# A change to a kernel

A Trainium2 kernel in raw Bass for eight cores. Each change is traced through the code before it is run; then its result is given, and at the end why.

## The inputs

From the reference program:

~~~python
kernel_name = 'mk_conv_preact_d1_conv_nchw128_79d41f'
_drawn_inputs = setup_inputs
def setup_inputs(seed: int = 0):
    np.random.seed(seed)
    _w = jnp.asarray
    def _rec_inputs():
        import jax
        import jax.numpy as jnp
        _gk = jax.random.key(seed)
        x = -8.268e-05 + 0.9999 * jax.random.normal(jax.random.fold_in(_gk, 1), (8, 128, 224, 224), jnp.float32)
        return x
    x = _rec_inputs()
    def _L0_conv_setup():
        import jax, jax.numpy as jnp
        import numpy as np
        WS = 7
        NUM_HEADS = 4
        key = jax.random.key(seed)
        k1, k2, k3 = jax.random.split(key, 3)
        B, C, H, W = (8, 128, 224, 224)
        x = jax.random.normal(k1, (B, C, H, W), dtype=jnp.float32)
        w_qkv = jax.random.normal(k2, (3 * C, C), dtype=jnp.float32) * C ** (-0.5)
        w_proj = jax.random.normal(k3, (C, C), dtype=jnp.float32) * C ** (-0.5)
        return {'x': x, 'w_qkv': w_qkv, 'w_proj': w_proj}
    _L0_conv_all = _L0_conv_setup()
    _L0_conv_in = {k: v for k, v in _L0_conv_all.items() if k in ('w_qkv', 'w_proj', )}
    del _L0_conv_all
    return {
        "x": x,
        "L0_conv_w_qkv": _L0_conv_in["w_qkv"],
        "L0_conv_w_proj": _L0_conv_in["w_proj"],
    }
def setup_inputs(seed=0):
    import zlib
    import numpy as np
    out = dict(_drawn_inputs(seed))
    spreads = {}
    factors = {}
    for name, (base, spread) in spreads.items():
        noise = np.random.default_rng([zlib.crc32(name.encode()), seed]).standard_normal(out[name].shape)
        drawn = base * np.exp(spread * noise) if base else spread * noise
        out[name] = jnp.asarray(drawn.astype(out[name].dtype))
    for name, factor in factors.items():
        out[name] = (out[name] * factor).astype(out[name].dtype)
    return out
~~~

## The kernel

This version passes the check below.

~~~python
import concourse.bass as bass
from concourse import mybir
from contextlib import ExitStack
FP32 = mybir.dt.float32
FP32R = mybir.dt.float32r
ALU = mybir.AluOpType
ACT = mybir.ActivationFunctionType
AX = mybir.AxisListType
WS = 7
N = WS * WS
NH = 4
GROUPS = 32
EPS = 1e-5
def window_attention_groupnorm_kernel(nc, x, w_qkv_t, w_proj_t, group_mean, out):
    P, PIXELS = x.shape
    C = P
    HD = C // NH
    SCALE = HD ** -0.5
    OCT = 8
    TOK = OCT * N
    UNIT = 2 * OCT
    UTOK = UNIT * N
    NUNIT = PIXELS // UTOK
    PAIRS = UNIT // 2
    PN = PAIRS * N
    HALF = P // 2
    UPS = 2
    STRIP = UPS * UTOK
    STRIPS = PIXELS // STRIP
    SLOTS = STRIPS // 2
    PIECES = STRIP // TOK
    COUNTS = PIXELS // TOK
    SLACK = HALF - N + 1
    BANK = 512
    ATTS, VALS = 4, 5
    assert NUNIT * UTOK == PIXELS and STRIPS * STRIP == PIXELS and STRIPS == 2 * SLOTS
    WARM_COUNT, WARM_COEF = 14, 12
    DEV, SPREAD, GROUP_STEPS = 1, 2, 4
    COEF_STEPS = 2
    ctx = ExitStack()
    with ctx:
        def sb(name, shape, dtype=FP32):
            return ctx.enter_context(nc.sbuf_tensor(name, shape, dtype))
        def pb(name, shape):
            return ctx.enter_context(nc.psum_tensor(name, shape, FP32))
        def sem(name):
            return ctx.enter_context(nc.semaphore(name))
        w_qkv = sb("w_qkv", [P, 3 * C])
        w_proj = sb("w_proj", [P, C])
        w_high = sb("w_high", [P, 2, C], FP32R)
        w_low = sb("w_low", [P, 2, C], FP32R)
        group = sb("group", [P, P])
        bn = sb("bn", [P, COUNTS, 6])
        mv = sb("mv", [P, 2])
        minus_mean = sb("minus_mean", [P, 1])
        dev = sb("dev", [P, 1])
        spread = sb("spread", [P, 1])
        gvar = sb("gvar", [P, 1])
        minus_half = sb("minus_half", [P, 1])
        coef = sb("coef", [P, 2])
        pixels = sb("pixels", [P, SLOTS, STRIP])
        xn = sb("xn", [P, 2, UNIT, HALF])
        xn_high = sb("xn_high", [P, 2, UTOK], FP32R)
        xn_low = sb("xn_low", [P, 2, UTOK], FP32R)
        keys = sb("keys", [P, 2, UTOK + SLACK])
        queries = sb("queries", [P, 2, UTOK])
        values = sb("values", [P, VALS, PAIRS, C])
        att = sb("att", [P, ATTS, NH, PN])
        smax = sb("smax", [P, PN])
        half = sb("half", [P, 2, PN])
        den = sb("den", [P, 2, PN])
        rden = sb("rden", [P, 2, PN])
        att_out = sb("att_out", [P, 2, PAIRS, 2, N])
        ps_s = pb("ps_scores", [P, NH, BANK])
        ps_o = pb("ps_out", [P, 2, BANK])
        ps_even = pb("ps_even", [P, BANK])
        ps_odd = pb("ps_odd", [P, BANK])
        GCOL = BANK - 1
        s_w = sem("weights_loaded")
        s_pad = sem("pads_set")
        s_x = [sem(f"strip_loaded{i}") for i in range(SLOTS)]
        s_piece = [sem(f"last_counted_octet_loaded{i}") for i in range(PIECES)]
        s_st = [sem(f"strip_stored{i}") for i in range(SLOTS)]
        s_bn = sem("strip_counted")
        s_mv = sem("channel_stats_ready")
        s_gm = sem("group_mean_in_psum")
        s_c = sem("group_steps_done")
        s_gv = sem("group_var_in_psum")
        s_cp = sem("coef_steps_done")
        s_wh = sem("weights_high_ready")
        s_wl = sem("weights_low_ready")
        s_xn = sem("unit_normalised")
        s_xh = sem("unit_high_ready")
        s_xl = sem("unit_low_ready")
        s_q_ps = sem("octet_q_in_psum")
        s_k_ps = sem("octet_k_in_psum")
        s_v_ps = sem("octet_v_in_psum")
        s_q = sem("octet_q_copied")
        s_k = sem("octet_k_copied")
        s_v = sem("octet_v_copied")
        s_s = sem("scores_in_psum")
        s_max = sem("max_ready")
        s_sub = sem("max_subtracted")
        s_e = sem("exp_ready")
        s_half = sem("half_sums_ready")
        s_den = sem("denominator_ready")
        s_r = sem("reciprocal_ready")
        s_att = sem("attention_ready")
        s_o_ps = sem("attended_in_psum")
        s_o = sem("attended_copied")
        s_p = sem("projected")
        s_res = sem("residual_added")
        def need(eng, semaphore, value):
            if value > 0:
                eng.wait_ge(semaphore, value)
        def plain(ap):
            return ap.bitcast(FP32)
        def octet_pixels(g):
            return pixels[:, g // PIECES % SLOTS, g % PIECES * TOK:(g % PIECES + 1) * TOK]
        def unit_pixels(u):
            return pixels[:, u // UPS % SLOTS, u % UPS * UTOK:(u % UPS + 1) * UTOK]
        def by_window(ap):
            return ap.rearrange("p (w n) -> p w n", n=N)
        def unit_tokens(u):
            return xn[:, u % 2, :, 0:N]
        counted = list(range(SLOTS, STRIPS)) + list(range(SLOTS))
        def loads_before(s):
            return (2 if s < SLOTS else 3) - (s % SLOTS == counted[-1])
        def steps(stages):
            offsets = [offset for _, offset in stages]
            for t in range(-max(offsets), NUNIT - min(offsets)):
                for stage, offset in stages:
                    if 0 <= t + offset < NUNIT:
                        stage(t + offset)
        block = ctx.enter_context(nc.Block())
        @block.sync
        def _(sp):
            def load(s):
                sp.dma_start(pixels[:, s % SLOTS, :],
                             x[:, s * STRIP:(s + 1) * STRIP]).then_inc(s_x[s % SLOTS], 16)
            for n, s in enumerate(counted[:-1]):
                need(sp, s_bn, n - SLOTS + 1)
                load(s)
                if n == 1:
                    sp.dma_start(w_qkv[:, :], w_qkv_t).then_inc(s_w, 16)
                    sp.dma_start(w_proj[:, :], w_proj_t).then_inc(s_w, 16)
                    sp.dma_start(group[:, :], group_mean).then_inc(s_w, 16)
            sp.wait_ge(s_bn, SLOTS)
            for o in range(PIECES):
                g = counted[-1] * PIECES + o
                sp.dma_start(octet_pixels(g), x[:, g * TOK:(g + 1) * TOK]).then_inc(s_piece[o], 16)
            for s in range(STRIPS - 1):
                sp.wait_ge(s_res, (s + 1) * UPS)
                sp.dma_start(out[:, s * STRIP:(s + 1) * STRIP],
                             pixels[:, s % SLOTS, :]).then_inc(s_st[s % SLOTS], 16)
                if 0 < s <= SLOTS:
                    sp.wait_ge(s_st[s - 1], 16)
                    load(s - 1 + SLOTS)
            for u in range(NUNIT - UPS, NUNIT):
                sp.wait_ge(s_res, u + 1)
                sp.dma_start(out[:, u * UTOK:(u + 1) * UTOK],
                             unit_pixels(u)).then_inc(s_st[SLOTS - 1], 16)
            for slot in range(SLOTS):
                sp.wait_ge(s_st[slot], 16 * (1 + (UPS if slot == SLOTS - 1 else 1)))
        @block.gpsimd
        def _(pool):
            pool.memset(xn[:, :, :, N:], 0.0).then_inc(s_pad, 1)
            pool.memset(keys[:, :, UTOK:], 0.0).then_inc(s_pad, 1)
            pool.memset(minus_half[:, :], -0.5).then_inc(s_pad, 1)
            pool.wait_ge(s_pad, 3)
            pool.wait_ge(s_c, GROUP_STEPS)
            pool.tensor_tensor(coef[:, 0:1], gvar[:, :], minus_half[:, :], ALU.pow).then_inc(s_cp, 1)
            pool.wait_ge(s_cp, 1)
            pool.tensor_tensor(coef[:, 1:2], minus_mean[:, :], coef[:, 0:1],
                               ALU.mult).then_inc(s_cp, 1)
            def low_part(u):
                if u == 0:
                    return
                pool.wait_ge(s_xl, u)
                pool.wait_ge(s_xn, u + 1)
                pool.wait_ge(s_xh, u + 1)
                need(pool, s_k_ps, 2 * (u - 1))
                pool.tensor_tensor(by_window(xn_low[:, u % 2, :]), unit_tokens(u),
                                   by_window(plain(xn_high[:, u % 2, :])),
                                   ALU.subtract).then_inc(s_xl, 1)
            def sum_halves(u):
                a = att[:, u % ATTS, :, :]
                pool.wait_ge(s_e, u + 1)
                need(pool, s_den, u)
                pool.tensor_tensor(half[:, :, :], a[:, 0:2, :], a[:, 2:4, :],
                                   ALU.add).then_inc(s_half, 1)
            def sum_heads(u):
                pool.wait_ge(s_half, u + 1)
                need(pool, s_r, u - 1)
                pool.tensor_tensor(den[:, u % 2, :], half[:, 0, :], half[:, 1, :],
                                   ALU.add).then_inc(s_den, 1)
            def normalise_attention(u):
                a = att[:, u % ATTS, :, :]
                pool.wait_ge(s_r, u + 1)
                pool.tensor_tensor(a, a, rden[:, u % 2, :].unsqueeze(1).broadcast_to([P, NH, PN]),
                                   ALU.mult).then_inc(s_att, 1)
            steps([(sum_halves, 0), (low_part, 3), (sum_heads, 0), (normalise_attention, -1)])
        @block.scalar
        def _(act):
            act.wait_ge(s_w, 48)
            act.activation(w_high[:, :, :].rearrange("p a c -> p (a c)"), w_qkv[:, 0:2 * C],
                           ACT.Copy).then_inc(s_wh, 1)
            act.wait_ge(s_cp, COEF_STEPS)
            def loaded(u):
                s = u // UPS
                act.wait_ge(s_x[s % SLOTS], 16 * loads_before(s))
            def normalise(u):
                if u == 0:
                    return
                loaded(u)
                act.wait_ge(s_xn, u)
                need(act, s_v_ps, 2 * (u - 1))
                act.activation(unit_tokens(u), by_window(unit_pixels(u)), ACT.Identity,
                               scale=coef[:, 0:1], bias=coef[:, 1:2]).then_inc(s_xn, 1)
            def high_part(u):
                loaded(u)
                need(act, s_k_ps, 2 * (u - 1))
                act.activation(xn_high[:, u % 2, :], unit_pixels(u), ACT.Identity,
                               scale=coef[:, 0:1], bias=coef[:, 1:2]).then_inc(s_xh, 1)
            def copy_q(u, o, ps):
                act.wait_ge(s_q_ps, 2 * u + o + 1)
                need(act, s_s, u - 1)
                act.activation(queries[:, u % 2, o * TOK:(o + 1) * TOK], ps[:, 0:TOK],
                               ACT.Copy).then_inc(s_q, 1)
            def copy_k(u, o, ps):
                act.wait_ge(s_k_ps, 2 * u + o + 1)
                need(act, s_s, u - 1)
                act.activation(keys[:, u % 2, o * TOK:(o + 1) * TOK], ps[:, 0:TOK],
                               ACT.Copy).then_inc(s_k, 1)
            def copy_v(u, o, ps):
                act.wait_ge(s_v_ps, 2 * u + o + 1)
                need(act, s_o_ps, u - VALS + 1)
                act.activation(values[:, u % VALS, o * PAIRS // 2:(o + 1) * PAIRS // 2, :],
                               ps[:, :].rearrange("p (a c) -> p a c", c=C), ACT.Copy).then_inc(s_v, 1)
            def copy_first_q(u):
                copy_q(u, 0, ps_even)
            def copy_first_k(u):
                copy_k(u, 0, ps_odd)
            def copy_first_v(u):
                copy_v(u, 0, ps_even)
            def copy_second_q(u):
                copy_q(u, 1, ps_odd)
            def copy_second_k(u):
                copy_k(u, 1, ps_even)
            def copy_second_v(u):
                copy_v(u, 1, ps_odd)
            def exp(u):
                a = att[:, u % ATTS, :, :]
                act.wait_ge(s_sub, u + 1)
                act.activation(a, a, ACT.Exp, scale=-SCALE).then_inc(s_e, 1)
            def copy_attended(u):
                act.wait_ge(s_o_ps, u + 1)
                need(act, s_p, u - 1)
                act.activation(att_out[:, u % 2, :, :, :].rearrange("p a j n -> p j a n"),
                               ps_o[:, :, 0:PN].rearrange("p j (a n) -> p j a n", n=N),
                               ACT.Copy).then_inc(s_o, 1)
            steps([(normalise, 1), (copy_first_v, 0), (copy_second_q, 0), (copy_attended, -4),
                   (copy_second_k, 0), (high_part, 2), (copy_second_v, 0), (exp, -1),
                   (copy_first_q, 1), (copy_first_k, 1)])
        @block.tensor
        def _(pe):
            def keep_warm(matmuls):
                for _ in range(matmuls):
                    pe.matmul(ps_odd[:, 0:2 * C], w_high[:, 0, :],
                              w_high[:, :, :].rearrange("p a c -> p (a c)"), start=True, stop=True)
            pe.wait_ge(s_wl, 1)
            pe.wait_ge(s_bn, STRIPS - 2)
            keep_warm(WARM_COUNT)
            pe.wait_ge(s_w, 48)
            pe.wait_ge(s_mv, 1)
            pe.matmul(ps_even[:, GCOL:GCOL + 1], group[:, :], mv[:, 0:1], start=True,
                      stop=True).then_inc(s_gm, 1)
            pe.wait_ge(s_c, SPREAD)
            pe.matmul(ps_even[:, GCOL:GCOL + 1], group[:, :], spread[:, :], start=True,
                      stop=True).then_inc(s_gv, 1)
            pe.wait_ge(s_pad, 3)
            keep_warm(WARM_COEF)
            pe.wait_ge(s_c, GROUP_STEPS)
            def three_passes(ps, w, u, o):
                high = xn_high[:, u % 2, o * TOK:(o + 1) * TOK]
                low = xn_low[:, u % 2, o * TOK:(o + 1) * TOK]
                pe.matmul(ps[:, 0:TOK], w_high[:, w, :], high, start=True, stop=False)
                pe.matmul(ps[:, 0:TOK], w_high[:, w, :], low, start=False, stop=False)
                return pe.matmul(ps[:, 0:TOK], w_low[:, w, :], high, start=False, stop=True)
            def project_v(u, o, ps):
                for a in range(PAIRS // 2):
                    w = o * OCT + 2 * a
                    mm = pe.matmul(ps[:, a * C:(a + 1) * C],
                                   xn[:, u % 2, w:w + 2, :].rearrange("p j n -> p (j n)"),
                                   w_qkv[:, 2 * C:3 * C], start=True, stop=True)
                return mm
            def first_q(u):
                pe.wait_ge(s_xl, u + 1)
                need(pe, s_k, 2 * u)
                three_passes(ps_even, 0, u, 0).then_inc(s_q_ps, 1)
            def first_k(u):
                need(pe, s_v, 2 * u)
                three_passes(ps_odd, 1, u, 0).then_inc(s_k_ps, 1)
            def first_v(u):
                pe.wait_ge(s_q, 2 * u + 1)
                project_v(u, 0, ps_even).then_inc(s_v_ps, 1)
            def second_q(u):
                pe.wait_ge(s_k, 2 * u + 1)
                three_passes(ps_odd, 0, u, 1).then_inc(s_q_ps, 1)
            def second_k(u):
                pe.wait_ge(s_v, 2 * u + 1)
                three_passes(ps_even, 1, u, 1).then_inc(s_k_ps, 1)
            def second_v(u):
                pe.wait_ge(s_q, 2 * u + 2)
                project_v(u, 1, ps_odd).then_inc(s_v_ps, 1)
            def scores(u):
                pe.wait_ge(s_q, 2 * u + 2)
                pe.wait_ge(s_k, 2 * u + 2)
                need(pe, s_sub, u)
                for a in range(PAIRS):
                    for j in range(2):
                        t = (2 * a + j) * N
                        for h in range(NH):
                            rows = slice(h * HD, (h + 1) * HD)
                            mm = pe.matmul(ps_s[j * HALF:(j + 1) * HALF, h, a * N:(a + 1) * N],
                                           keys[rows, u % 2, t:t + HALF],
                                           queries[rows, u % 2, t:t + N], start=True, stop=True)
                mm.then_inc(s_s, 1)
            def attend(u):
                pe.wait_ge(s_att, u + 1)
                pe.wait_ge(s_v, 2 * u + 2)
                need(pe, s_res, u)
                for a in range(PAIRS):
                    for j in range(2):
                        rows = slice(j * HALF, j * HALF + N)
                        for h in range(NH):
                            mm = pe.matmul(ps_o[h * HD:(h + 1) * HD, j, a * N:(a + 1) * N],
                                           values[rows, u % VALS, a, h * HD:(h + 1) * HD],
                                           att[rows, u % ATTS, h, a * N:(a + 1) * N],
                                           start=True, stop=True)
                mm.then_inc(s_o_ps, 1)
            def project(u):
                pe.wait_ge(s_o, u + 1)
                tokens = att_out[:, u % 2, :, :, :].rearrange("p a j n -> p (a j n)")
                for o in range(2):
                    mm = pe.matmul(ps_o[:, o, 0:TOK], w_proj[:, :],
                                   tokens[:, o * TOK:(o + 1) * TOK], start=True, stop=True)
                mm.then_inc(s_p, 1)
            steps([(first_q, 1), (scores, 0), (first_k, 1), (first_v, 1), (second_q, 1), (attend, -3),
                   (second_k, 1), (second_v, 1), (project, -3)])
        @block.vector
        def _(dve):
            dve.wait_ge(s_wh, 1)
            dve.tensor_tensor(w_low[:, :, :].rearrange("p a c -> p (a c)"), w_qkv[:, 0:2 * C],
                              plain(w_high[:, :, :]).rearrange("p a c -> p (a c)"),
                              ALU.subtract).then_inc(s_wl, 1)
            dve.wait_ge(s_pad, 3)
            for n, s in enumerate(counted):
                if n < STRIPS - 1:
                    dve.wait_ge(s_x[s % SLOTS], 16 * (n // SLOTS + 1))
                for o in range(PIECES):
                    if n == STRIPS - 1:
                        dve.wait_ge(s_piece[o], 16)
                    ins = dve.bn_stats(bn[:, n * PIECES + o, :], octet_pixels(s * PIECES + o))
                ins.then_inc(s_bn, 1)
            dve.wait_ge(s_bn, STRIPS)
            dve.bn_aggr(mv[:, :], bn[:, :, :].rearrange("p a t -> p (a t)")).then_inc(s_mv, 1)
            dve.wait_ge(s_mv, 1)
            dve.wait_ge(s_gm, 1)
            dve.tensor_tensor(dev[:, :], mv[:, 0:1], ps_even[:, GCOL:GCOL + 1],
                              ALU.subtract).then_inc(s_c, 1)
            dve.wait_ge(s_c, DEV)
            dve.scalar_tensor_tensor(spread[:, :], dev[:, :], dev[:, :], mv[:, 1:2], ALU.mult,
                                     ALU.add).then_inc(s_c, 1)
            dve.tensor_tensor(minus_mean[:, :], dev[:, :], mv[:, 0:1], ALU.subtract).then_inc(s_c, 1)
            dve.wait_ge(s_gv, 1)
            dve.tensor_scalar(gvar[:, :], ps_even[:, GCOL:GCOL + 1], EPS, None, ALU.add).then_inc(s_c, 1)
            dve.wait_ge(s_cp, COEF_STEPS)
            dve.tensor_scalar(unit_tokens(0), by_window(unit_pixels(0)), coef[:, 0:1], coef[:, 1:2],
                              ALU.mult, ALU.add).then_inc(s_xn, 1)
            dve.wait_ge(s_xn, 1)
            dve.wait_ge(s_xh, 1)
            dve.tensor_tensor(by_window(xn_low[:, 0, :]), unit_tokens(0),
                              by_window(plain(xn_high[:, 0, :])), ALU.subtract).then_inc(s_xl, 1)
            def max_of_heads(u):
                dve.wait_ge(s_s, u + 1)
                need(dve, s_sub, u)
                dve.tensor_reduce(smax[:, :], ps_s[:, :, 0:PN].rearrange("p h n -> p n h"), AX.X,
                                  ALU.max).then_inc(s_max, 1)
            def subtract_max(u):
                dve.wait_ge(s_max, u + 1)
                need(dve, s_o_ps, u - ATTS + 1)
                dve.tensor_tensor(att[:, u % ATTS, :, :],
                                  smax[:, :].unsqueeze(1).broadcast_to([P, NH, PN]),
                                  ps_s[:, :, 0:PN], ALU.subtract).then_inc(s_sub, 1)
            def reciprocal(u):
                dve.wait_ge(s_den, u + 1)
                need(dve, s_att, u - 1)
                dve.reciprocal(rden[:, u % 2, :], den[:, u % 2, :]).then_inc(s_r, 1)
            def add_residual(u):
                dve.wait_ge(s_p, u + 1)
                px = unit_pixels(u).rearrange("p (o t) -> p o t", o=2)
                dve.tensor_tensor(px, ps_o[:, :, 0:TOK], px, ALU.add).then_inc(s_res, 1)
            steps([(reciprocal, -2), (max_of_heads, 0), (subtract_max, 0), (add_residual, -3)])
def kernel(x, L0_conv_w_qkv, L0_conv_w_proj):
    import numpy as np
    import concourse.bacc as bacc
    from concourse.bass_utils import run_bass_kernel_spmd
    x = np.asarray(x)
    B, C, H, W = x.shape
    windows = x.reshape(B, C, H // WS, WS, W // WS, WS).transpose(0, 1, 2, 4, 3, 5)
    windows = np.ascontiguousarray(windows).reshape(B, C, H * W)
    size = C // GROUPS
    shared = {
        "w_qkv_t": np.ascontiguousarray(np.asarray(L0_conv_w_qkv).T),
        "w_proj_t": np.ascontiguousarray(np.asarray(L0_conv_w_proj).T),
        "group_mean": np.kron(np.eye(GROUPS, dtype=np.float32),
                              np.full((size, size), 1.0 / size, np.float32)),
    }
    maps = [{"x": windows[b], **shared} for b in range(B)]
    nc = bacc.Bacc("TRN2", target_bir_lowering=False, num_devices=B)
    args = [nc.dram_tensor(n, a.shape, FP32, kind="ExternalInput").ap() for n, a in maps[0].items()]
    out = nc.dram_tensor("out", windows.shape[1:], FP32, kind="ExternalOutput").ap()
    window_attention_groupnorm_kernel(nc, *args, out)
    r = run_bass_kernel_spmd(nc, maps, core_ids=list(range(B)))
    y = np.stack([r.results[b]["out"] for b in range(B)])
    y = y.reshape(B, C, H // WS, W // WS, WS, WS).transpose(0, 1, 2, 4, 3, 5)
    return np.ascontiguousarray(y).reshape(B, C, H, W)
~~~

## The check

Each version is built for the chip and then run in the instruction-level simulator with its race detector on. The run must end, and the outputs must be finite and agree with the reference within bounds. A version can fail by a data race, a semaphore race, a deadlock, NaN or inf, wrong values, a read of memory that it has not written, or a refusal by the build. The simulator fills memory that was never written with NaN and refuses most reads of bytes that still belong to an earlier tile.

## Change 1, to the kernel above

~~~diff
--- before.py
+++ after.py
@@ -32,7 +32,8 @@
     COUNTS = PIXELS // TOK
     SLACK = HALF - N + 1
     BANK = 512
-    ATTS, VALS = 4, 5
+    RING = 2
+    EXPS = 4
     assert NUNIT * UTOK == PIXELS and STRIPS * STRIP == PIXELS and STRIPS == 2 * SLOTS
     WARM_COUNT, WARM_COEF = 14, 12
     DEV, SPREAD, GROUP_STEPS = 1, 2, 4
@@ -49,6 +50,7 @@
         w_proj = sb("w_proj", [P, C])
         w_high = sb("w_high", [P, 2, C], FP32R)
         w_low = sb("w_low", [P, 2, C], FP32R)
+        bias = sb("bias", [P, 2])
         group = sb("group", [P, P])
         bn = sb("bn", [P, COUNTS, 6])
         mv = sb("mv", [P, 2])
@@ -64,8 +66,9 @@
         xn_low = sb("xn_low", [P, 2, UTOK], FP32R)
         keys = sb("keys", [P, 2, UTOK + SLACK])
         queries = sb("queries", [P, 2, UTOK])
-        values = sb("values", [P, VALS, PAIRS, C])
-        att = sb("att", [P, ATTS, NH, PN])
+        values = sb("values", [P, RING, PAIRS, C])
+        expd = sb("expd", [P, EXPS, NH, PN])
+        att = sb("att", [P, RING, NH, PN])
         smax = sb("smax", [P, PN])
         half = sb("half", [P, 2, PN])
         den = sb("den", [P, 2, PN])
@@ -89,15 +92,12 @@
         s_cp = sem("coef_steps_done")
         s_wh = sem("weights_high_ready")
         s_wl = sem("weights_low_ready")
-        s_xn = sem("unit_normalised")
+        s_bias_ps = sem("bias_in_psum")
+        s_bias = sem("bias_copied")
         s_xh = sem("unit_high_ready")
-        s_xl = sem("unit_low_ready")
+        s_k_ps = sem("octet_k_in_psum")
         s_q_ps = sem("octet_q_in_psum")
-        s_k_ps = sem("octet_k_in_psum")
         s_v_ps = sem("octet_v_in_psum")
-        s_q = sem("octet_q_copied")
-        s_k = sem("octet_k_copied")
-        s_v = sem("octet_v_copied")
         s_s = sem("scores_in_psum")
         s_max = sem("max_ready")
         s_sub = sem("max_subtracted")
@@ -105,10 +105,15 @@
         s_half = sem("half_sums_ready")
         s_den = sem("denominator_ready")
         s_r = sem("reciprocal_ready")
+        s_o_ps = sem("attended_in_psum")
+        s_p = sem("projected")
+        s_low = sem("unit_low_ready")
+        s_xn = sem("unit_normalised")
+        s_even = sem("even_bank_copied")
+        s_odd = sem("odd_bank_copied")
+        s_free = sem("scores_used")
         s_att = sem("attention_ready")
-        s_o_ps = sem("attended_in_psum")
         s_o = sem("attended_copied")
-        s_p = sem("projected")
         s_res = sem("residual_added")
         def need(eng, semaphore, value):
             if value > 0:
@@ -150,14 +155,16 @@
                 g = counted[-1] * PIECES + o
                 sp.dma_start(octet_pixels(g), x[:, g * TOK:(g + 1) * TOK]).then_inc(s_piece[o], 16)
             for s in range(STRIPS - 1):
-                sp.wait_ge(s_res, (s + 1) * UPS)
+                sp.wait_ge(s_o_ps, (s + 1) * UPS + 1)
                 sp.dma_start(out[:, s * STRIP:(s + 1) * STRIP],
                              pixels[:, s % SLOTS, :]).then_inc(s_st[s % SLOTS], 16)
                 if 0 < s <= SLOTS:
                     sp.wait_ge(s_st[s - 1], 16)
                     load(s - 1 + SLOTS)
             for u in range(NUNIT - UPS, NUNIT):
-                sp.wait_ge(s_res, u + 1)
+                sp.wait_ge(s_o_ps, min(u + 2, NUNIT))
+                if u == NUNIT - 1:
+                    sp.wait_ge(s_res, 1)
                 sp.dma_start(out[:, u * UTOK:(u + 1) * UTOK],
                              unit_pixels(u)).then_inc(s_st[SLOTS - 1], 16)
             for slot in range(SLOTS):
@@ -168,23 +175,19 @@
             pool.memset(keys[:, :, UTOK:], 0.0).then_inc(s_pad, 1)
             pool.memset(minus_half[:, :], -0.5).then_inc(s_pad, 1)
             pool.wait_ge(s_pad, 3)
+            def low_part(u):
+                pool.wait_ge(s_xh, u + 1)
+                pool.tensor_tensor(xn_low[:, u % RING, :], unit_pixels(u), plain(xn_high[:, u % RING, :]),
+                                   ALU.subtract).then_inc(s_low, 1)
+            for u in range(RING):
+                low_part(u)
             pool.wait_ge(s_c, GROUP_STEPS)
             pool.tensor_tensor(coef[:, 0:1], gvar[:, :], minus_half[:, :], ALU.pow).then_inc(s_cp, 1)
             pool.wait_ge(s_cp, 1)
             pool.tensor_tensor(coef[:, 1:2], minus_mean[:, :], coef[:, 0:1],
                                ALU.mult).then_inc(s_cp, 1)
-            def low_part(u):
-                if u == 0:
-                    return
-                pool.wait_ge(s_xl, u)
-                pool.wait_ge(s_xn, u + 1)
-                pool.wait_ge(s_xh, u + 1)
-                need(pool, s_k_ps, 2 * (u - 1))
-                pool.tensor_tensor(by_window(xn_low[:, u % 2, :]), unit_tokens(u),
-                                   by_window(plain(xn_high[:, u % 2, :])),
-                                   ALU.subtract).then_inc(s_xl, 1)
             def sum_halves(u):
-                a = att[:, u % ATTS, :, :]
+                a = expd[:, u % EXPS, :, :]
                 pool.wait_ge(s_e, u + 1)
                 need(pool, s_den, u)
                 pool.tensor_tensor(half[:, :, :], a[:, 0:2, :], a[:, 2:4, :],
@@ -195,62 +198,70 @@
                 pool.tensor_tensor(den[:, u % 2, :], half[:, 0, :], half[:, 1, :],
                                    ALU.add).then_inc(s_den, 1)
             def normalise_attention(u):
-                a = att[:, u % ATTS, :, :]
                 pool.wait_ge(s_r, u + 1)
-                pool.tensor_tensor(a, a, rden[:, u % 2, :].unsqueeze(1).broadcast_to([P, NH, PN]),
+                need(pool, s_o_ps, u - RING + 1)
+                pool.tensor_tensor(att[:, u % RING, :, :], expd[:, u % EXPS, :, :],
+                                   rden[:, u % 2, :].unsqueeze(1).broadcast_to([P, NH, PN]),
                                    ALU.mult).then_inc(s_att, 1)
-            steps([(sum_halves, 0), (low_part, 3), (sum_heads, 0), (normalise_attention, -1)])
+            def next_low_part(u):
+                if u >= RING:
+                    low_part(u)
+            steps([(normalise_attention, -2), (next_low_part, 3), (sum_halves, 0), (sum_heads, 0)])
         @block.scalar
         def _(act):
-            act.wait_ge(s_w, 48)
-            act.activation(w_high[:, :, :].rearrange("p a c -> p (a c)"), w_qkv[:, 0:2 * C],
-                           ACT.Copy).then_inc(s_wh, 1)
-            act.wait_ge(s_cp, COEF_STEPS)
             def loaded(u):
                 s = u // UPS
                 act.wait_ge(s_x[s % SLOTS], 16 * loads_before(s))
+            def high_part(u):
+                loaded(u)
+                need(act, s_k_ps, 2 * (u - RING + 1))
+                act.activation(xn_high[:, u % RING, :], unit_pixels(u), ACT.Copy).then_inc(s_xh, 1)
+            for u in range(RING):
+                high_part(u)
+            act.wait_ge(s_w, 48)
+            act.wait_ge(s_cp, 1)
+            act.activation(w_high[:, :, :].rearrange("p a c -> p (a c)"), w_qkv[:, 0:2 * C],
+                           ACT.Copy, scale=coef[:, 0:1]).then_inc(s_wh, 1)
+            act.wait_ge(s_cp, COEF_STEPS)
+            act.wait_ge(s_bias, 1)
+            def next_high_part(u):
+                if u >= RING:
+                    high_part(u)
             def normalise(u):
-                if u == 0:
-                    return
                 loaded(u)
-                act.wait_ge(s_xn, u)
-                need(act, s_v_ps, 2 * (u - 1))
+                need(act, s_v_ps, 2 * (u - RING + 1))
                 act.activation(unit_tokens(u), by_window(unit_pixels(u)), ACT.Identity,
                                scale=coef[:, 0:1], bias=coef[:, 1:2]).then_inc(s_xn, 1)
-            def high_part(u):
-                loaded(u)
-                need(act, s_k_ps, 2 * (u - 1))
-                act.activation(xn_high[:, u % 2, :], unit_pixels(u), ACT.Identity,
-                               scale=coef[:, 0:1], bias=coef[:, 1:2]).then_inc(s_xh, 1)
-            def copy_q(u, o, ps):
+            def copy_q(u, o, ps, copied):
                 act.wait_ge(s_q_ps, 2 * u + o + 1)
-                need(act, s_s, u - 1)
-                act.activation(queries[:, u % 2, o * TOK:(o + 1) * TOK], ps[:, 0:TOK],
-                               ACT.Copy).then_inc(s_q, 1)
-            def copy_k(u, o, ps):
+                need(act, s_s, u - RING + 1)
+                act.activation(queries[:, u % RING, o * TOK:(o + 1) * TOK], ps[:, 0:TOK],
+                               ACT.Identity, bias=bias[:, 0:1]).then_inc(copied, 1)
+            def copy_k(u, o, ps, copied):
                 act.wait_ge(s_k_ps, 2 * u + o + 1)
-                need(act, s_s, u - 1)
-                act.activation(keys[:, u % 2, o * TOK:(o + 1) * TOK], ps[:, 0:TOK],
-                               ACT.Copy).then_inc(s_k, 1)
-            def copy_v(u, o, ps):
+                need(act, s_s, u - RING + 1)
+                act.activation(keys[:, u % RING, o * TOK:(o + 1) * TOK], ps[:, 0:TOK],
+                               ACT.Identity, bias=bias[:, 1:2]).then_inc(copied, 1)
+            def copy_v(u, o, ps, copied):
                 act.wait_ge(s_v_ps, 2 * u + o + 1)
-                need(act, s_o_ps, u - VALS + 1)
-                act.activation(values[:, u % VALS, o * PAIRS // 2:(o + 1) * PAIRS // 2, :],
-                               ps[:, :].rearrange("p (a c) -> p a c", c=C), ACT.Copy).then_inc(s_v, 1)
+                need(act, s_o_ps, u - RING + 1)
+                act.activation(values[:, u % RING, o * PAIRS // 2:(o + 1) * PAIRS // 2, :],
+                               ps[:, :].rearrange("p (a c) -> p a c", c=C),
+                               ACT.Copy).then_inc(copied, 1)
+            def copy_first_k(u):
+                copy_k(u, 0, ps_even, s_even)
             def copy_first_q(u):
-                copy_q(u, 0, ps_even)
-            def copy_first_k(u):
-                copy_k(u, 0, ps_odd)
+                copy_q(u, 0, ps_odd, s_odd)
+            def copy_second_q(u):
+                copy_q(u, 1, ps_even, s_even)
             def copy_first_v(u):
-                copy_v(u, 0, ps_even)
-            def copy_second_q(u):
-                copy_q(u, 1, ps_odd)
+                copy_v(u, 0, ps_odd, s_odd)
+            def copy_second_v(u):
+                copy_v(u, 1, ps_even, s_even)
             def copy_second_k(u):
-                copy_k(u, 1, ps_even)
-            def copy_second_v(u):
-                copy_v(u, 1, ps_odd)
+                copy_k(u, 1, ps_odd, s_odd)
             def exp(u):
-                a = att[:, u % ATTS, :, :]
+                a = expd[:, u % EXPS, :, :]
                 act.wait_ge(s_sub, u + 1)
                 act.activation(a, a, ACT.Exp, scale=-SCALE).then_inc(s_e, 1)
             def copy_attended(u):
@@ -259,16 +270,16 @@
                 act.activation(att_out[:, u % 2, :, :, :].rearrange("p a j n -> p j a n"),
                                ps_o[:, :, 0:PN].rearrange("p j (a n) -> p j a n", n=N),
                                ACT.Copy).then_inc(s_o, 1)
-            steps([(normalise, 1), (copy_first_v, 0), (copy_second_q, 0), (copy_attended, -4),
-                   (copy_second_k, 0), (high_part, 2), (copy_second_v, 0), (exp, -1),
-                   (copy_first_q, 1), (copy_first_k, 1)])
+            steps([(copy_attended, -4), (copy_second_k, 0), (copy_second_v, -3), (copy_first_k, 1),
+                   (next_high_part, 2), (copy_first_q, 1), (exp, -1), (copy_second_q, 1),
+                   (copy_first_v, -2), (normalise, -1)])
         @block.tensor
         def _(pe):
             def keep_warm(matmuls):
                 for _ in range(matmuls):
-                    pe.matmul(ps_odd[:, 0:2 * C], w_high[:, 0, :],
-                              w_high[:, :, :].rearrange("p a c -> p (a c)"), start=True, stop=True)
-            pe.wait_ge(s_wl, 1)
+                    pe.matmul(ps_odd[:, 0:2 * C], xn_high[:, 0, 0:C], xn_high[:, 0, 0:2 * C],
+                              start=True, stop=True)
+            pe.wait_ge(s_xh, 1)
             pe.wait_ge(s_bn, STRIPS - 2)
             keep_warm(WARM_COUNT)
             pe.wait_ge(s_w, 48)
@@ -280,10 +291,16 @@
                       stop=True).then_inc(s_gv, 1)
             pe.wait_ge(s_pad, 3)
             keep_warm(WARM_COEF)
-            pe.wait_ge(s_c, GROUP_STEPS)
+            pe.wait_ge(s_cp, COEF_STEPS)
+            for w in range(2):
+                mm = pe.matmul(ps_even[:, GCOL - w:GCOL - w + 1], w_qkv[:, w * C:(w + 1) * C],
+                               coef[:, 1:2], start=True, stop=True)
+            mm.then_inc(s_bias_ps, 1)
+            pe.wait_ge(s_wl, 1)
+            pe.wait_ge(s_bias, 1)
             def three_passes(ps, w, u, o):
-                high = xn_high[:, u % 2, o * TOK:(o + 1) * TOK]
-                low = xn_low[:, u % 2, o * TOK:(o + 1) * TOK]
+                high = xn_high[:, u % RING, o * TOK:(o + 1) * TOK]
+                low = xn_low[:, u % RING, o * TOK:(o + 1) * TOK]
                 pe.matmul(ps[:, 0:TOK], w_high[:, w, :], high, start=True, stop=False)
                 pe.matmul(ps[:, 0:TOK], w_high[:, w, :], low, start=False, stop=False)
                 return pe.matmul(ps[:, 0:TOK], w_low[:, w, :], high, start=False, stop=True)
@@ -294,66 +311,85 @@
                                    xn[:, u % 2, w:w + 2, :].rearrange("p j n -> p (j n)"),
                                    w_qkv[:, 2 * C:3 * C], start=True, stop=True)
                 return mm
+            def first_k(u):
+                pe.wait_ge(s_low, 1).then_inc(s_low, -1)
+                if u > 0:
+                    pe.wait_ge(s_even, 1).then_inc(s_even, -1)
+                three_passes(ps_even, 1, u, 0).then_inc(s_k_ps, 1)
             def first_q(u):
-                pe.wait_ge(s_xl, u + 1)
-                need(pe, s_k, 2 * u)
-                three_passes(ps_even, 0, u, 0).then_inc(s_q_ps, 1)
-            def first_k(u):
-                need(pe, s_v, 2 * u)
-                three_passes(ps_odd, 1, u, 0).then_inc(s_k_ps, 1)
+                if u > 0:
+                    pe.wait_ge(s_odd, 1).then_inc(s_odd, -1)
+                three_passes(ps_odd, 0, u, 0).then_inc(s_q_ps, 1)
+            def second_q(u):
+                pe.wait_ge(s_even, 1).then_inc(s_even, -1)
+                three_passes(ps_even, 0, u, 1).then_inc(s_q_ps, 1)
+            def second_k(u):
+                pe.wait_ge(s_odd, 1).then_inc(s_odd, -1)
+                three_passes(ps_odd, 1, u, 1).then_inc(s_k_ps, 1)
             def first_v(u):
-                pe.wait_ge(s_q, 2 * u + 1)
-                project_v(u, 0, ps_even).then_inc(s_v_ps, 1)
-            def second_q(u):
-                pe.wait_ge(s_k, 2 * u + 1)
-                three_passes(ps_odd, 0, u, 1).then_inc(s_q_ps, 1)
-            def second_k(u):
-                pe.wait_ge(s_v, 2 * u + 1)
-                three_passes(ps_even, 1, u, 1).then_inc(s_k_ps, 1)
+                pe.wait_ge(s_xn, 1).then_inc(s_xn, -1)
+                if u != NUNIT - 3:
+                    pe.wait_ge(s_odd, 1).then_inc(s_odd, -1)
+                project_v(u, 0, ps_odd).then_inc(s_v_ps, 1)
             def second_v(u):
-                pe.wait_ge(s_q, 2 * u + 2)
-                project_v(u, 1, ps_odd).then_inc(s_v_ps, 1)
+                if u < NUNIT - 3:
+                    pe.wait_ge(s_even, 1).then_inc(s_even, -1)
+                project_v(u, 1, ps_even).then_inc(s_v_ps, 1)
             def scores(u):
-                pe.wait_ge(s_q, 2 * u + 2)
-                pe.wait_ge(s_k, 2 * u + 2)
-                need(pe, s_sub, u)
+                if u == NUNIT - 1:
+                    pe.wait_ge(s_odd, 1).then_inc(s_odd, -1)
+                if u > 0:
+                    pe.wait_ge(s_free, 1).then_inc(s_free, -1)
                 for a in range(PAIRS):
                     for j in range(2):
                         t = (2 * a + j) * N
                         for h in range(NH):
                             rows = slice(h * HD, (h + 1) * HD)
                             mm = pe.matmul(ps_s[j * HALF:(j + 1) * HALF, h, a * N:(a + 1) * N],
-                                           keys[rows, u % 2, t:t + HALF],
-                                           queries[rows, u % 2, t:t + N], start=True, stop=True)
+                                           keys[rows, u % RING, t:t + HALF],
+                                           queries[rows, u % RING, t:t + N], start=True, stop=True)
                 mm.then_inc(s_s, 1)
             def attend(u):
-                pe.wait_ge(s_att, u + 1)
-                pe.wait_ge(s_v, 2 * u + 2)
-                need(pe, s_res, u)
+                if u >= NUNIT - 4:
+                    pe.wait_ge(s_even, 1).then_inc(s_even, -1)
+                if u == NUNIT - 1:
+                    pe.wait_ge(s_odd, 1).then_inc(s_odd, -1)
+                pe.wait_ge(s_att, 1).then_inc(s_att, -1)
+                if u > 0:
+                    pe.wait_ge(s_res, 1).then_inc(s_res, -1)
                 for a in range(PAIRS):
                     for j in range(2):
                         rows = slice(j * HALF, j * HALF + N)
                         for h in range(NH):
                             mm = pe.matmul(ps_o[h * HD:(h + 1) * HD, j, a * N:(a + 1) * N],
-                                           values[rows, u % VALS, a, h * HD:(h + 1) * HD],
-                                           att[rows, u % ATTS, h, a * N:(a + 1) * N],
+                                           values[rows, u % RING, a, h * HD:(h + 1) * HD],
+                                           att[rows, u % RING, h, a * N:(a + 1) * N],
                                            start=True, stop=True)
                 mm.then_inc(s_o_ps, 1)
             def project(u):
-                pe.wait_ge(s_o, u + 1)
-                tokens = att_out[:, u % 2, :, :, :].rearrange("p a j n -> p (a j n)")
+                pe.wait_ge(s_o, 1).then_inc(s_o, -1)
+                tokens = att_out[:, u % RING, :, :, :].rearrange("p a j n -> p (a j n)")
                 for o in range(2):
                     mm = pe.matmul(ps_o[:, o, 0:TOK], w_proj[:, :],
                                    tokens[:, o * TOK:(o + 1) * TOK], start=True, stop=True)
                 mm.then_inc(s_p, 1)
-            steps([(first_q, 1), (scores, 0), (first_k, 1), (first_v, 1), (second_q, 1), (attend, -3),
-                   (second_k, 1), (second_v, 1), (project, -3)])
+            def step(t):
+                for stage, offset in ((attend, -4), (second_v, -3), (second_k, 0), (project, -4),
+                                      (first_k, 1), (first_q, 1), (scores, 0), (second_q, 1),
+                                      (first_v, -2)):
+                    if 0 <= t + offset < NUNIT:
+                        stage(t + offset)
+            FULL = 5
+            TURNS = (NUNIT - 1 - FULL) // 2
+            for t in range(-1, FULL):
+                step(t)
+            with pe.Fori(0, TURNS):
+                step(FULL)
+                step(FULL + 1)
+            for t in range(FULL + 2 * TURNS, NUNIT + 4):
+                step(t)
         @block.vector
         def _(dve):
-            dve.wait_ge(s_wh, 1)
-            dve.tensor_tensor(w_low[:, :, :].rearrange("p a c -> p (a c)"), w_qkv[:, 0:2 * C],
-                              plain(w_high[:, :, :]).rearrange("p a c -> p (a c)"),
-                              ALU.subtract).then_inc(s_wl, 1)
             dve.wait_ge(s_pad, 3)
             for n, s in enumerate(counted):
                 if n < STRIPS - 1:
@@ -375,13 +411,14 @@
             dve.tensor_tensor(minus_mean[:, :], dev[:, :], mv[:, 0:1], ALU.subtract).then_inc(s_c, 1)
             dve.wait_ge(s_gv, 1)
             dve.tensor_scalar(gvar[:, :], ps_even[:, GCOL:GCOL + 1], EPS, None, ALU.add).then_inc(s_c, 1)
-            dve.wait_ge(s_cp, COEF_STEPS)
-            dve.tensor_scalar(unit_tokens(0), by_window(unit_pixels(0)), coef[:, 0:1], coef[:, 1:2],
-                              ALU.mult, ALU.add).then_inc(s_xn, 1)
-            dve.wait_ge(s_xn, 1)
-            dve.wait_ge(s_xh, 1)
-            dve.tensor_tensor(by_window(xn_low[:, 0, :]), unit_tokens(0),
-                              by_window(plain(xn_high[:, 0, :])), ALU.subtract).then_inc(s_xl, 1)
+            dve.wait_ge(s_wh, 1)
+            dve.scalar_tensor_tensor(w_low[:, :, :].rearrange("p a c -> p (a c)"), w_qkv[:, 0:2 * C],
+                                     coef[:, 0:1], plain(w_high[:, :, :]).rearrange("p a c -> p (a c)"),
+                                     ALU.mult, ALU.subtract).then_inc(s_wl, 1)
+            dve.wait_ge(s_bias_ps, 1)
+            dve.tensor_scalar(bias[:, 0:1], ps_even[:, GCOL:GCOL + 1], 1.0, None, ALU.mult)
+            dve.tensor_scalar(bias[:, 1:2], ps_even[:, GCOL - 1:GCOL], 1.0, None,
+                              ALU.mult).then_inc(s_bias, 1)
             def max_of_heads(u):
                 dve.wait_ge(s_s, u + 1)
                 need(dve, s_sub, u)
@@ -389,13 +426,14 @@
                                   ALU.max).then_inc(s_max, 1)
             def subtract_max(u):
                 dve.wait_ge(s_max, u + 1)
-                need(dve, s_o_ps, u - ATTS + 1)
-                dve.tensor_tensor(att[:, u % ATTS, :, :],
+                need(dve, s_den, u - EXPS + 3)
+                dve.tensor_tensor(expd[:, u % EXPS, :, :],
                                   smax[:, :].unsqueeze(1).broadcast_to([P, NH, PN]),
                                   ps_s[:, :, 0:PN], ALU.subtract).then_inc(s_sub, 1)
+                if u < NUNIT - 1:
+                    dve.wait_ge(s_sub, u + 1).then_inc(s_free, 1)
             def reciprocal(u):
                 dve.wait_ge(s_den, u + 1)
-                need(dve, s_att, u - 1)
                 dve.reciprocal(rden[:, u % 2, :], den[:, u % 2, :]).then_inc(s_r, 1)
             def add_residual(u):
                 dve.wait_ge(s_p, u + 1)
~~~

### Trace

Step 1. The diff, hunk by hunk.
- `RING = 2`, `EXPS = 4` replace `ATTS, VALS`. `values` goes from 5 slots to 2, `att` to 2, and `expd` (4 slots) and `bias` are new.
- Semaphores: `s_q/s_k/s_v/s_xl` go; `s_bias_ps, s_bias, s_low, s_even, s_odd, s_free` come.
- SP stores wait on `s_o_ps` instead of `s_res`.
- Pool: `low_part` uses raw pixels; `normalise_attention` goes from `expd` to `att`, offset -2.
- ACT: raw `high_part`, `w_high` scaled by `coef`, biased q/k copies, new stage order.
- PE: consuming waits (`then_inc(s, -1)`), a bias matmul, and a `Fori` over two steps.
- DVE: `w_low` scaled, bias copies, `s_free`; the `s_att` wait in `reciprocal` goes.

Step 2. Constants and space. PIXELS = 50176, UTOK = 784, NUNIT = 64, STRIPS = 32, SLOTS = 16. Values lose 12288 B per partition, `expd` plus `att` gain 12544 B, and `bias` adds 8. The sum is about 204.6 kB (pixels 100352, expd 25088, att 12544, and so on) against about 212,800, so it fits by about 8 kB.

Step 3. Even bank. PE writes per step t: `second_v(t-3)`, `first_k(t+1)`, `second_q(t+1)`. ACT copies them in the same order. At t=-1 `first_k(0)` has no wait and `second_q(0)` consumes its copy; at t=0 `first_k(1)` consumes the copy of `second_q(0)`. At t=3 `second_v(0)` consumes the copy of `second_q(3)`. At t=63 `second_v(60)` (60 < 61) consumes the copy of `second_q(63)`. At t=64 `attend(60)` consumes the copy of `second_v(60)`, then `second_v(61)` writes without its own wait, correctly. Increments: 192. Consumptions: 63+64+61+4 = 192.

Step 4. Odd bank: `second_k(t)`, `first_q(t+1)`, `first_v(t-2)`, with ACT again in that order. At t=63 `second_k(63)` consumes the copy of `first_v(60)`, `scores(63)` consumes the copy of `second_k(63)`, and `first_v(61)` skips (`u != NUNIT - 3`). `attend(63)` consumes the copy of `first_v(63)`. Consumptions 64+63+63+1+1 = 192 match 192 increments.

Step 5. Do `scores` and `attend` still see finished copies, with the `s_q/s_k/s_v` waits gone? For `scores(u)`: the first-k copy is consumed by `second_q(u)`, first-q by `second_k(u)`, second-q by `first_k(u+1)` (or `second_v(60)` when u=63), and second-k by `first_q(u+1)` (or the explicit wait). All precede `scores(u)`. For `attend(u)`: `first_k(u+4)` consumes the second-v copy at step u+3, and the extra waits cover u ≥ 60. First-v is consumed by the next odd write (or, for u = 63, by the explicit wait in `attend(63)`). Nothing is uncovered.

Step 6. The loop: FULL = 5, TURNS = 29, covering t = 5..62, with tail 63..67. The body's slots come from steps 5 and 6, so parity repeats. No special case falls in it: `scores(63)`, `first_v(61)`, `second_v(61)` and `attend(60)` belong to t ≥ 63. The PE waits inside are all relative, so repeating them is sound.

Step 7. Can `subtract_max(u)` overwrite `expd` while `normalise_attention(u-4)` reads it? It waits `s_den >= u-1`, i.e. `sum_heads(u-2)`. At Pool step u-2, `normalise_attention(u-4)` is issued before `sum_heads(u-2)`. The Trainium skill's GPSIMD page has each core finish its share before the next instruction and completion require all eight cores, so `sum_heads` being complete implies the earlier read is over. The same order covers `rden`: `reciprocal(u)` waits `s_den >= u+1`, and Pool step u issues `normalise_attention(u-2)` first.

Step 8. Two-slot rings. `att` waits `s_o_ps >= u-1`, so `attend(u-2)` is done. `values` waits the same. `xn` waits `s_v_ps >= 2(u-1)`, ending with `second_v(u-2)`. `xn_high` waits `s_k_ps >= 2(u-1)`; `second_k(u-2)` is the last q/k reader, and PE matmuls complete in program order. `xn_low(u)` follows `s_xh`, which inherits that wait.

Step 9. Cycle check. Pool step t holds `low_part(t+3)` before `sum_halves(t)`. It needs `high_part(t+3)` (ACT step t+1), which needs `second_k(t+1)` (PE step t+1). Ahead of that stands `attend(t-3)`, needing `normalise_attention(t-3)` of Pool step t-1 and the residual of t-4. DVE's `add_residual(t-3)` waits for PE step t+1's project, whose inputs are `attend(t-3)` and `copy_attended(t-3)`, the first stage of ACT step t+1. ACT step t's `exp(t-1)` needs only subtract t-1. No edge returns.

Step 10. SP and `s_res`. `attend(u)` consumes residual u-1, so `s_o_ps >= 2s+3` means the residual for unit 2s+1 landed. The largest value is 63 for s=30. For unit 63, `s_o_ps >= 64` precedes `s_res >= 1`; the 63 earlier increments are already consumed, so only `add_residual(63)` can meet that wait.

Step 11. `s_free`: the DVE waits `s_sub >= u+1` before incrementing, so the bank read has completed; 63 increments meet 63 waits. Each consumed semaphore has one producer engine and PE as sole consumer.

Step 12. Prologue. Early `high_part(0/1)` waits `s_x[0] >= 32`, which is strip 0's second load. Strip 15, which arrives through `s_piece`, is read by ACT only after `s_cp`. `keep_warm` reads `xn_high` slot 0 after `s_xh >= 1`. The bias matmuls rewrite `ps_even` columns 511 and 510 after `s_cp >= 2`, so after `gvar` was read; PE waits `s_bias` before `first_k(0)`.

Step 13. Algebra. `w_qkv` partitions are input channels, so scaling by `coef[:, 0:1]` per partition folds the norm's scale; the bias is W·shift, q at column GCOL and k at GCOL-1, matching `bias` 0 and 1. `w_low = w*coef - w_high` follows `s_wh`. Values still use normalised `xn`. A per-partition pointer scale is an ordinary ACTIVATE operand; the Trainium skill's ScalarE page allows it for scale and bias.

Step 14. Weighing. No unordered access, unbalanced count or cycle appears. The riskiest new access is the `expd` slot reuse, closed by `need(dve, s_den, u - EXPS + 3)` with the Pool's order. What remains uncertain is how the checker treats decrementing waits inside a hardware loop. The forecast is a pass.

Verdict before the run: it passes the check (chance of passing: 77 in 100).

### Result

The version passed the check. It also gave the right result on a Trainium2 chip.

## Why change 1 passed

A near version failed with a data race:

~~~text
PsumBankConflict: PSUM bank conflict (core 0): PE WRITE(ps_out) and the earlier DVE READ(ps_out) both use PSUM bank 4, partitions 0-31, and nothing orders them: the earlier instruction is DVE instruction #151 and engine PE is only synchronized with DVE instructions through #150.
Prior Instruction I-4339 : DVE TensorTensor wait:S[projected]>=2 out=[dt.float32@pixels_set+784:[[25088, 128], [1, 784]]] in=[dt.float32@ps_out_set:[[1024, 128], [512, 2], [1, 392]], dt.float32@pixels_set+784:[[25088, 128], [1, 784]]] op=AluOpType.add  update:S[residual_added]++1
[cut]
~~~

From that version to this one:

~~~diff
--- before.py
+++ after.py
@@ -380,11 +380,12 @@
                     if 0 <= t + offset < NUNIT:
                         stage(t + offset)
-            TURNS = (NUNIT - 1 - 4) // 2
-            for t in range(-1, 4):
+            FULL = 5
+            TURNS = (NUNIT - 1 - FULL) // 2
+            for t in range(-1, FULL):
                 step(t)
             with pe.Fori(0, TURNS):
-                step(4)
-                step(5)
-            for t in range(4 + 2 * TURNS, NUNIT + 4):
+                step(FULL)
+                step(FULL + 1)
+            for t in range(FULL + 2 * TURNS, NUNIT + 4):
                 step(t)
         @block.vector
~~~

The fragile place is the loop on PE. `pe.Fori(0, TURNS)` repeats instructions issued once, so a Python test such as `if u > 0:` is settled for all 29 trips by the unit of the first. `attend(u)` runs at step u+4. With `FULL = 5` the body is built for t=5 and 6, so `attend(1)` and `attend(2)` both carry `pe.wait_ge(s_res, 1).then_inc(s_res, -1)`, and `attend(0)`, which must not wait, is built outside.

In the near version the body began with `step(4)`, hence with `attend(0)` and no `s_res` wait. The first trip is harmless, but the second reuses that waitless body for unit 2. The message fits: the earlier DVE read is unit 1's residual (`projected>=2`, pixels offset 784, reading `ps_out`). The printed part does not name the PE instruction, but that residual waits for `project(1)`, and the next PE write of `ps_out` after `project(1)` is `attend(2)`. The rule on `Fori` comes from the code, the conflict from the message, and the PSUM page says two engines on one bank and quadrant must be kept apart.

In the passing version the residual of u-1 precedes every `attend(u)` with u > 0. The SP stores on `s_o_ps` also lean on this wait.

The trace in hindsight. The forecast was right, but step 6 named only late special cases (`scores(63)`, `first_v(61)`, `second_v(61)`, `attend(60)`). It missed the early ones, of which `attend(0)` at t=4 is the last and the one the near version broke. Its "No special case falls in it" is true; step 10 used the `s_res` wait without testing it inside the loop.

Step 5 is false in two places. "first-q by `second_k(u)`" holds only for u ≤ 2; from u=3 `first_v(u-3)` consumes it. "second-q by `first_k(u+1)`" also holds only for u ≤ 2; from u=3 `second_v(u-3)` does, as step 3 shows for u=3. All still precede `scores(u)`. Step 12 misnames a load: `s_x[0] >= 32` marks the second load into slot 0, which is the only load of strip 0; the first was strip 16.

The result settles step 14's doubt about decrementing waits in the loop.

To carry over. When unrolled steps become a hardware loop whose body is built once, evaluate each Python guard at the units of the first trip. A wait skipped for unit 0 is skipped on every trip if unit 0 falls in the body.
